# A change to a kernel

A Trainium2 kernel in raw Bass. Each change is traced through the code before it is run; then its result is given, and at the end why.

## The inputs

The reference program's inputs, by name, type and shape:

~~~text
L0_attn_x: float32 [4, 1024, 256]
L0_attn_Wqkvg: float32 [1024, 256]
L0_attn_bqkvg: float32 [1024]
L0_attn_wave_frequency: float32 [16]
L0_attn_wave_damping: float32 [16]
L0_attn_wave_phase: float32 [16]
L0_attn_field_coupling: float32 [16, 16]
L0_attn_Wout: float32 [256, 256]
L0_attn_bout: float32 [256]
L0_ffn_w_gate: float32 [704, 256]
L0_ffn_w_up: float32 [704, 256]
L0_ffn_w_down: float32 [256, 704]
L1_attn_w_qkv: float32 [256, 768]
L1_attn_w_out: float32 [256, 256]
L1_attn_b_out: float32 [256]
L1_ffn_Wr: float32 [256, 8]
L1_ffn_Wg: float32 [8, 256, 512]
L1_ffn_Wu: float32 [8, 256, 512]
L1_ffn_Wd: float32 [8, 512, 256]
L1_ffn_Sg: float32 [256, 512]
L1_ffn_Su: float32 [256, 512]
L1_ffn_Sd: float32 [512, 256]
~~~

## The kernel

This version passes the check below. Parts that the changes do not touch are left out, as marked.

~~~python
import concourse.bass as bass
from concourse import mybir
from contextlib import ExitStack
F32 = mybir.dt.float32
F32R = mybir.dt.float32r
BF16 = mybir.dt.bfloat16
U32, U16 = mybir.dt.uint32, mybir.dt.uint16
ALU = mybir.AluOpType
ACT = mybir.ActivationFunctionType
AX = mybir.AxisListType
P = 128
B, N, D = 4, 1024, 256
T = B * N
NT = T // P
TB = N // P
KD = D // P
NCH = T // 512
CH = 512
HEADS, G = 16, 512
HD = D // HEADS
LAST = G - 2
EPS = 1e-5
SCALE = D ** -0.5
TWO_PI = 6.2831850
ROUND = 12582912.0
C_ID, C_IOTA, C_CAUSAL, C_CHAN = 0, 128, 640, 896
C_HALF = 912
C_EPS = 920
C_TRI, C_ONE, C_DOWN = 928, 1056, 1184
C_END = 1192
FF = 704
FFP = 768
FT = FFP // P
E = 8
EH = 512
EW = 2 * KD * EH + EH // P * D
SLOT = 2 * EW
EARLY = 6
NE = 2 * NT + E - 1
PLACE = (0, 1, 6, 7, 4, 5, 2, 3)
NP = NT // 2
BLK = 16
BELOW_ONE = 1 - 2.0 ** -24
def wait(eng, sem, n):
    if not isinstance(n, int) or n > 0:
        eng.wait_ge(sem, n)
def live(u, first, end):
    return not isinstance(u, int) or first <= u < end
def halves(c, h):
    return c // 2 * 3 + h if isinstance(c, int) else (c - h) + (c - h) // 2 + h
def build(nc, cst, xT, x, wqkvgT, wave_cols, bias_cols, coupling_rows, woutT, bout, wgu_rows, wd_rows, wqk_T, wo_rows, bo, wr, experts, out, last=4):
    ctx = ExitStack()
    with ctx:
        place = {"at": 0, "top": 0}
        def sb(name, shape, dt=F32):
            size = 4
            for s in shape[1:]:
                size *= s
            t = nc.alloc_sbuf_tensor_at(name, shape, dt, offset=base + place["at"])
            place["at"] += (size + 31) // 32 * 32
            place["top"] = max(place["top"], place["at"])
            return t
        def sem(name):
            return ctx.enter_context(nc.semaphore(name))
        arena = ctx.enter_context(nc.sbuf_tensor("arena", [P, 206 * 1024 // 4], F32))
        base = nc.sbuf_base - 206 * 1024
        PS = ctx.enter_context(nc.psum_tensor("PS", [P, 8, 512], F32))
        X = sb("X", [P, NT, D])
        C = sb("C", [P, C_END])
        ident = C[:, C_ID:C_ID + P]
        st6 = sb("st6", [P, 8, 6])
        mv = sb("mv", [P, 8, 2])
        rstd = sb("rstd", [P, 8])
        zrow = sb("zrow", [P, D])
        kept = place["at"]
        XS = nc.dram_tensor("tokens_by_expert", [NE * P, D], F32).ap()
        YS = nc.dram_tensor("expert_outputs", [NE * P, D], F32).ap()
# ... lines 78 to 85 left out
        QG = sb("QG", [P, KD, 2, N])
        DEP = sb("DEP", [P, KD, CH])
# ... lines 88 to 103 left out
        woraw = sb("woraw", [P, KD, D])
        print("wave attention ends at", place["at"])
        place["at"] = kept
        WGh, WGl = sb("WGh", [P, 2 * KD, FFP], F32R), sb("WGl", [P, 2 * KD, FFP], F32R)
        WDh, WDl = sb("WDh", [P, FT, D], F32R), sb("WDl", [P, FT, D], F32R)
        wrow = sb("wrow", [P, 3, 2 * FFP])
        wsc, winv = sb("wsc", [P, 2 * FFP // BLK]), sb("winv", [P, 2 * FFP // BLK])
        wq1, wq2 = sb("wq1", [P, 2 * FFP]), sb("wq2", [P, 2 * FFP], BF16)
        bx, bm, bsc = sb("bx", [P, 2, 2 * D]), sb("bm", [P, 2, 2 * D], BF16), sb("bsc", [P, 2, 2 * D // BLK])
        hx, hm, hsc = sb("hx", [P, 2, 2 * FF]), sb("hm", [P, 2, 2 * FF], BF16), sb("hsc", [P, 2, 2 * FF // BLK])
        binv, hinv = sb("binv", [P, 2 * D // BLK]), sb("hinv", [P, 2 * FF // BLK])
        bq, hq = sb("bq", [P, 2 * D]), sb("hq", [P, 2, 2, FFP])
        bxh, bxl = sb("bxh", [P, 2, 2, KD, P], F32R), sb("bxl", [P, 2, 2, KD, P], F32R)
        hs, hu, hv = (sb(n, [P, 2, FF]) for n in ("hs", "hu", "hv"))
        hth, htl = sb("hth", [P, 2, FT, P], F32R), sb("htl", [P, 2, FT, P], F32R)
        bmv, brs, bnm = sb("bmv", [P, 2, 2, 2]), sb("brs", [P, 2, 2]), sb("bnm", [P, 2, 2])
        print("feed-forward ends at", place["at"])
        (ld_b, wq_a, wq_b, wt, wt_hi, wt_lo, xq_a, xq_b, xt, xt_hi, xt_lo, gu, silu, hmul, hq_a, hq_b, ht, ht_hi, ht_lo,
         down, b_sum, b_mv, b_rs, b_ln, up_, hv_used) = (sem("b_" + n) for n in (
            "ld", "wq_a", "wq_b", "wt", "wt_hi", "wt_lo", "xq_a", "xq_b", "xt", "xt_hi", "xt_lo", "gu", "silu", "hmul",
            "hq_a", "hq_b", "ht", "ht_hi", "ht_lo", "down", "sum", "mv", "rs", "ln", "up", "hv_used"))
        place["at"] = kept
        cw = sb("cw", [P, 3, KD, D])
        cwh, cwl = sb("cwh", [P, 3, KD, D], F32R), sb("cwl", [P, 3, KD, D], F32R)
        QKh, QKl = sb("QKh", [P, 2, KD, D], F32R), sb("QKl", [P, 2, KD, D], F32R)
        ob2 = sb("ob2", [P, D])
        XTh, XTl = sb("XTh", [P, 2, KD, P + CH], F32R), sb("XTl", [P, 2, KD, P + CH], F32R)
        YTh, YTl = sb("YTh", [P, 2, KD, CH], F32R), sb("YTl", [P, 2, KD, CH], F32R)
        Zh, Zl = sb("Zh", [P, 2, 5, D], F32R), sb("Zl", [P, 2, 5, D], F32R)
        xc = sb("xc", [P, 2, 4, D])
        c_xc = sem("c_xc")
        sc = sb("sc", [P, 4, D])
        sneg, ssum, sinv = (sb(n, [P, 4]) for n in ("sneg", "ssum", "sinv"))
        PTh, PTl = sb("PTh", [P, 4, D], F32R), sb("PTl", [P, 4, D], F32R)
        print("windowed attention ends at", place["at"])
# ... lines 139 to 148 left out
        gate = sb("gate", [P, 2, NT])
        of_tile = sb("of_tile", [P, NE + 1], mybir.dt.int32)
        cum_tiles = sb("cum_tiles", [P, E], mybir.dt.int32)
        heh, hel = sb("heh", [P, 2, 4, P], F32R), sb("hel", [P, 2, 4, P], F32R)
        xe = sb("xe", [P, 2, D])
        ye = sb("ye", [P, 2, D])
        print("experts end at", place["at"])
        place["at"] = kept
        dxc = sb("dxc", [P, 2, 4, D])
        DTh, DTl = sb("DTh", [P, 2, KD, CH], F32R), sb("DTl", [P, 2, KD, CH], F32R)
        Hh, Hl = sb("Hh", [P, 4, CH], F32R), sb("Hl", [P, 4, CH], F32R)
        gs, hb = sb("gs", [P, 2, EH]), sb("hb", [P, 2, EH])
        xeh, xel = sb("xeh", [P, 2, KD, P], F32R), sb("xel", [P, 2, KD, P], F32R)
        slot_at = place["at"]
        EWs = sb("EWs", [P, 2 * SLOT], F32R)
# ... lines 164 to 176 left out
        SH = sb("SH", [P, 4 * EARLY, D])
# ... lines 178 to 206 left out
        def _(sp):
# ... lines 208 to 224 left out
            if last >= 2:
                sp.wait_ge(ln_done, B)
                for i in range(2):
                    sp.dma_start(wrow[:, i], wgu_rows[:, i]).then_inc(ld_b, 16)
                sp.dma_start(wrow[:, 2], wd_rows).then_inc(ld_b, 16)
            if last >= 3:
                sp.wait_ge(b_ln, NT // 2)
                sp.dma_start(cw[:, 0:2], wqk_T).then_inc(c_ld, 16)
                sp.dma_start(cw[:, 2], wo_rows).then_inc(c_ld, 16)
                sp.dma_start(ob2[:], bo.partition_broadcast(P)).then_inc(c_ld, 16)
            if last >= 4:
                sp.dma_start(raw[:, 1], experts[E]).then_inc(d_raw, 16)
                sp.dma_start(wrr[:], wr).then_inc(d_ld, 16)
                sp.dma_start(raw[:, 0], experts[0]).then_inc(d_raws[0], 16)
                sp.wait_ge(d_shi, 1)
# ... lines 240 to 265 left out
        def _(act):
# ... lines 267 to 351 left out
            def x_high(u, par):
                act.wait_ge(xt, u + 1)
                wait(act, gu, 2 * (u - 1))
                act.activation(bxh[:, par].rearrange("p t k c -> p (t k c)"), PS[:, 4], ACT.Copy).then_inc(xt_hi, 1)
            def gate_up(t, i):
                act.wait_ge(gu, t + 1)
                wait(act, hmul, t - 1)
                act.activation(hs[:, i].rearrange("p (a c) -> p a c", a=2), PS[:, 0:2, 0:FF // 2], ACT.Silu).then_inc(silu, 1)
                act.activation(hu[:, i].rearrange("p (a c) -> p a c", a=2), PS[:, 2:4, 0:FF // 2], ACT.Copy).then_inc(up_, 1)
            def h_high(t, i):
                act.wait_ge(ht, t + 1)
                wait(act, down, t - 1)
                act.activation(hth[:, i].rearrange("p a c -> p (a c)"),
                               PS[:, 5:7].rearrange("p a c -> p (a c)")[:, 0:FFP], ACT.Copy).then_inc(ht_hi, 1)
            def normalise(v, par):
                act.wait_ge(b_rs, v + 1)
                for i in range(2):
                    last_ = act.activation(X[:, 2 * v + i], X[:, 2 * v + i], ACT.Identity, scale=brs[:, par, i:i + 1], bias=bnm[:, par, i:i + 1])
                last_.then_inc(b_ln, 1)
            def step(u, par):
                if live(u, 3, NP + 3):
                    h_high(2 * u - 5, 1)
                if live(u, 4, NP + 4):
                    normalise(u - 4, par)
                if live(u, 0, NP):
                    gate_up(2 * u, 0)
                if live(u, -1, NP - 1):
                    x_high(u + 1, 1 - par)
                if live(u, 2, NP + 2):
                    h_high(2 * u - 4, 0)
                if live(u, 0, NP):
                    gate_up(2 * u + 1, 1)
            for u in range(-1, 4):
                step(u, u % 2)
            with act.Fori(2, NP // 2 - 1) as r:
                step(2 * r, 0)
                step(2 * r + 1, 1)
            for u in range(NP - 2, NP + 4):
                step(u, u % 2)
            if last < 3:
                return
            act.wait_ge(b_ln, NT // 2)
            act.preload_act_table(ACT.Exp)
            act.wait_ge(c_ld, 48)
            act.activation(cwh[:].rearrange("p a k c -> p (a k c)"), cw[:].rearrange("p a k c -> p (a k c)"), ACT.Copy).then_inc(c_whi, 1)
            for j in range(2):
                act.wait_ge(c_wp, j + 1)
                act.activation(QKh[:, j].rearrange("p k c -> p (k c)"), PS[:, j], ACT.Copy, scale=(SCALE, 1.0)[j]).then_inc(c_whi2, 1)
            def prepare(c, h):
                act.wait_ge(c_xt, c + 1)
                act.activation(XTh[:, h, :, P:], PS[:, 0:2], ACT.Copy).then_inc(c_xhi, 1)
                if h == 1:
                    act.activation(XTh[:, 1, :, 0:P], XTh[:, 0, :, CH:].bitcast(F32), ACT.Copy).then_inc(c_xhi, 1)
                act.wait_ge(c_y, c + 1)
                act.activation(YTh[:, h], PS[:, 2:4], ACT.Copy).then_inc(c_yhi, 1)
                act.wait_ge(c_z, c + 1)
                act.activation(Zh[:, h, 1:].rearrange("p (a t) d -> p a (t d)", a=2), PS[:, 0:2], ACT.Copy).then_inc(c_zhi, 1)
                if h == 1:
                    act.activation(Zh[:, 1, 0], Zh[:, 0, 4].bitcast(F32), ACT.Copy).then_inc(c_zhi, 1)
            def attend(c, h):
                for w in range(4):
                    if w % 2 == 0:
                        act.wait_ge(c_max, 2 * c + w // 2 + 1)
                    act.activation(sc[:, w], sc[:, w], ACT.Exp, bias=sneg[:, w:w + 1], accum_out=ssum[:, w:w + 1]).then_inc(c_exp, 1)
                for w in range(2):
                    act.wait_ge(c_pt, 2 * c + w + 1)
                    wait(act, c_pv, 2 * c)
                    act.activation(PTh[:, 2 * w:2 * w + 2].rearrange("p a c -> p (a c)"), PS[:, 6 + w], ACT.Copy).then_inc(c_phi, 1)
            prepare(0, 0)
            with act.Fori(0, B - 1) as b:
                prepare(2 * b + 1, 1)
                attend(2 * b, 0)
                prepare(2 * b + 2, 0)
                attend(2 * b + 1, 1)
            if last >= 4:
                act.wait_ge(d_raw, 16)
                act.activation(SWh[:], raw[:, 1], ACT.Copy).then_inc(d_shi, 1)
                act.wait_ge(d_ld, 16)
                act.activation(wrh[:], wrr[:], ACT.Copy).then_inc(d_shi, 1)
            prepare(NCH - 1, 1)
            attend(NCH - 2, 0)
            attend(NCH - 1, 1)
            if last < 4:
                return
            def x_high(n, h, bank):
                act.wait_ge(d_xt, n + 1)
                act.activation(DTh[:, h], PS[:, bank:bank + 2], ACT.Copy).then_inc(d_xhi, 1)
# ... lines 439 to 513 left out
        def _(pool):
# ... lines 515 to 592 left out
            def step(u, par):
                if live(u, -1, NP - 1):
                    x_grid(u + 1, 1 - par)
                if live(u, 2, NP + 2):
                    h_grid(u - 2, par)
                if live(u, 0, NP):
                    hidden(u)
                if live(u, 3, NP + 3):
                    deviation(u - 3, 1 - par)
# ... lines 602 to 607 left out
                step(u, u % 2)
            if last < 3:
                return
            pool.wait_ge(b_ln, NT // 2)
            pool.memset(XTh[:, 0, :, 0:P].bitcast(F32), 0.0)
            pool.memset(XTl[:, 0, :, 0:P].bitcast(F32), 0.0).then_inc(c_bias, 1)
            pool.wait_ge(c_ld, 48)
            def bias2(c, h):
                wait(pool, c_xt, c - 1 if h else c)
                rows = X[:, bass.ds(4 * c, 4)]
                pool.tensor_tensor(xc[:, h], rows, zrow[:, :].unsqueeze(1).to_broadcast([P, 4, D]), ALU.add).then_inc(c_xc, 1)
                pool.drain()
                pool.tensor_tensor(rows, rows, ob2[:, :].unsqueeze(1).to_broadcast([P, 4, D]), ALU.add).then_inc(c_bias, 1)
            def deviation2(c):
                pool.wait_ge(c_mv, c + 1)
                pool.tensor_tensor(rstd[:, 0:4], mv[:, 0:4, 1], C[:, C_EPS:C_EPS + 4], ALU.add)
                pool.drain()
                pool.tensor_tensor(rstd[:, 0:4], rstd[:, 0:4], C[:, C_HALF:C_HALF + 4], ALU.pow).then_inc(c_rs, 1)
            bias2(0, 0)
            with pool.Fori(0, B - 1) as b:
                for h in range(2):
                    bias2(2 * b + h + 1, 1 - h)
                    deviation2(2 * b + h)
            bias2(NCH - 1, 1)
            deviation2(NCH - 2)
            deviation2(NCH - 1)
            if last < 4:
                return
            def split_expert(e):
# ... lines 637 to 687 left out
        def _(dve):
# ... lines 689 to 904 left out
            def x_low(u, par):
                dve.wait_ge(xt_hi, u + 1)
                dve.tensor_tensor(bxl[:, par].rearrange("p t k c -> p (t k c)"), PS[:, 4],
                                  bxh[:, par].rearrange("p t k c -> p (t k c)").bitcast(F32), ALU.subtract).then_inc(xt_lo, 1)
# ... lines 909 to 912 left out
            def residual(v):
                wait(dve, b_rs, v - 1)
                dve.wait_ge(down, 2 * v + 2)
                rows = X[:, bass.ds(2 * v, 2)]
                dve.tensor_tensor(rows, PS[:, 7].rearrange("p (t d) -> p t d", d=D), rows, ALU.add).then_inc(b_sum, 1)
            def statistics(v, par):
                dve.drain()
                for i in range(2):
                    dve.bn_stats(st6[:, i], X[:, 2 * v + i])
                dve.drain()
                for i in range(2):
                    last_ = dve.bn_aggr(bmv[:, par, i], st6[:, i])
                last_.then_inc(b_mv, 1)
# ... lines 926 to 947 left out
                    to_grid(*grid)
                if live(u, 3, NP + 3):
                    statistics(u - 3, 1 - par)
            for u in range(-2, 4):
                step(u, u % 2)
            with dve.Fori(2, NP // 2 - 1) as r:
                step(2 * r, 0)
                step(2 * r + 1, 1)
            for u in range(NP - 2, NP + 3):
                step(u, u % 2)
            if last < 3:
                return
            dve.wait_ge(b_ln, NP)
            dve.wait_ge(c_whi, 1)
            dve.tensor_tensor(cwl[:].rearrange("p a k c -> p (a k c)"), cw[:].rearrange("p a k c -> p (a k c)"),
                              cwh[:].rearrange("p a k c -> p (a k c)").bitcast(F32), ALU.subtract).then_inc(c_wlo, 1)
            for j in range(2):
                dve.wait_ge(c_whi2, j + 1)
                dve.scalar_tensor_tensor(QKl[:, j].rearrange("p k c -> p (k c)"), PS[:, j], (SCALE, 1.0)[j],
                                         QKh[:, j].rearrange("p k c -> p (k c)").bitcast(F32), ALU.mult, ALU.subtract).then_inc(c_wlo2, 1)
            def prepare(c, h):
                dve.wait_ge(c_xhi, halves(c, h) + 1)
                dve.tensor_tensor(XTl[:, h, :, P:], PS[:, 0:2], XTh[:, h, :, P:].bitcast(F32), ALU.subtract).then_inc(c_xlo, 1)
                if h == 1:
                    dve.tensor_copy(XTl[:, 1, :, 0:P], XTl[:, 0, :, CH:].bitcast(F32)).then_inc(c_xlo, 1)
                dve.wait_ge(c_yhi, c + 1)
                dve.tensor_tensor(YTl[:, h], PS[:, 2:4], YTh[:, h].bitcast(F32), ALU.subtract).then_inc(c_ylo, 1)
                dve.wait_ge(c_zhi, halves(c, h) + 1)
                dve.tensor_tensor(Zl[:, h, 1:].rearrange("p (a t) d -> p a (t d)", a=2), PS[:, 0:2],
                                  Zh[:, h, 1:].rearrange("p (a t) d -> p a (t d)", a=2).bitcast(F32), ALU.subtract).then_inc(c_zlo, 1)
                if h == 1:
                    dve.tensor_copy(Zl[:, 1, 0], Zl[:, 0, 4].bitcast(F32)).then_inc(c_zlo, 1)
            def attend(c, h):
                for w in range(2):
                    dve.wait_ge(c_sim, 2 * c + w + 1)
                    if w == 0:
                        wait(dve, c_pt, 2 * c)
                    dve.tensor_tensor(sc[:, 2 * w:2 * w + 2], PS[:, 4 + w].rearrange("p (a c) -> p a c", a=2),
                                      C[:, C_CAUSAL:C_CAUSAL + 2 * P].unsqueeze(1).to_broadcast([P, 2, 2 * P]), ALU.add)
                    dve.drain()
                    dve.tensor_reduce(sneg[:, 2 * w:2 * w + 2], sc[:, 2 * w:2 * w + 2], AX.X, ALU.max, negate=True).then_inc(c_max, 1)
                dve.wait_ge(c_exp, 4 * c + 4)
                dve.reciprocal(sinv[:], ssum[:])
                for w in range(2):
                    dve.wait_ge(c_phi, 2 * c + w + 1)
                    dve.tensor_tensor(PTl[:, 2 * w:2 * w + 2].rearrange("p a c -> p (a c)"), PS[:, 6 + w],
                                      PTh[:, 2 * w:2 * w + 2].rearrange("p a c -> p (a c)").bitcast(F32), ALU.subtract).then_inc(c_plo, 1)
                dve.wait_ge(c_bias, c + 2)
                for w in range(4):
                    if w % 2 == 0:
                        dve.wait_ge(c_pv, 2 * c + w // 2 + 1)
                    dve.scalar_tensor_tensor(X[:, 4 * c + w], PS[:, 4 + w // 2, (w % 2) * D:(w % 2 + 1) * D], sinv[:, w:w + 1],
                                             X[:, 4 * c + w], ALU.mult, ALU.add).then_inc(c_res, 1)
                dve.drain()
                for i in range(4):
                    dve.bn_stats(st6[:, i], X[:, 4 * c + i])
                dve.drain()
                for i in range(4):
                    last_ = dve.bn_aggr(mv[:, i], st6[:, i])
                last_.then_inc(c_mv, 1)
                dve.wait_ge(c_rs, c + 1)
                for i in range(4):
                    last_ = dve.tensor_scalar(X[:, 4 * c + i], X[:, 4 * c + i], mv[:, i, 0:1], rstd[:, i:i + 1],
                                              ALU.subtract, ALU.mult)
                last_.then_inc(c_ln, 1)
            prepare(0, 0)
            with dve.Fori(0, B - 1) as b:
                prepare(2 * b + 1, 1)
                attend(2 * b, 0)
                prepare(2 * b + 2, 0)
                attend(2 * b + 1, 1)
            if last >= 4:
                dve.wait_ge(d_shi, 2)
                dve.tensor_tensor(SWl[:], raw[:, 1], SWh[:].bitcast(F32), ALU.subtract).then_inc(d_slo, 1)
                dve.tensor_tensor(wrl[:], wrr[:], wrh[:].bitcast(F32), ALU.subtract).then_inc(d_slo, 1)
            prepare(NCH - 1, 1)
            attend(NCH - 2, 0)
            attend(NCH - 1, 1)
            if last < 4:
                return
            def copy_rows(n, c, h):
                wait(dve, d_xt, n - 1)
                dve.tensor_copy(dxc[:, h], X[:, bass.ds(4 * c, 4)]).then_inc(d_xc, 1)
            def x_low(n, h, bank):
                dve.wait_ge(d_xhi, n + 1)
                dve.tensor_tensor(DTl[:, h], PS[:, bank:bank + 2], DTh[:, h].bitcast(F32), ALU.subtract).then_inc(d_xlo, 1)
# ... lines 1034 to 1208 left out
        def _(pe):
            def three(out_, wh, wl, vh, vl, first, last_):
                pe.matmul(out_, wh, vh, start=first, stop=False)
                pe.matmul(out_, wh, vl, start=False, stop=False)
                return pe.matmul(out_, wl, vh, start=False, stop=last_)
# ... lines 1214 to 1282 left out
            def x_transpose(u):
                pe.wait_ge(xq_b, u + 1)
                wait(pe, xt_lo, u)
                for j in range(2 * KD):
                    t = pe.transpose(PS[:, 4, j * P:(j + 1) * P], bq[:, j * P:(j + 1) * P], ident)
                t.then_inc(xt, 1)
# ... lines 1289 to 1311 left out
            def step(u, par):
                if live(u, 0, NP):
                    gate_up(u, par, 0)
                if live(u, -1, NP - 1):
                    x_transpose(u + 1)
                if live(u, 3, NP + 3):
                    down_(u - 3, 1)
                if live(u, 2, NP + 2):
                    h_transpose(u - 2, par, 0)
                if live(u, 0, NP):
                    gate_up(u, par, 1)
                if live(u, 2, NP + 2):
                    down_(u - 2, 0)
                    h_transpose(u - 2, par, 1)
            for u in range(-1, 4):
                step(u, u % 2)
            with pe.Fori(2, NP // 2 - 1) as r:
                step(2 * r, 0)
                step(2 * r + 1, 1)
            for u in range(NP - 2, NP + 3):
                step(u, u % 2)
            if last < 3:
                return
            pe.wait_ge(c_wlo, 1)
            pe.wait_ge(b_sum, NP)
            for j in range(2):
                for m in range(KD):
                    for k in range(KD):
                        a = 0 if j == 0 else 1
                        r = 1 if j == 0 else 2
                        mm = three(PS[:, j, m * D:(m + 1) * D], cwh[:, a, k, m * P:(m + 1) * P], cwl[:, a, k, m * P:(m + 1) * P],
                                   cwh[:, r, k], cwl[:, r, k], k == 0, k == KD - 1)
                mm.then_inc(c_wp, 1)
            pe.wait_ge(c_wlo2, 2)
            pe.wait_ge(b_ln, NT // 2)
            pe.wait_ge(c_bias, 1)
            def prepare(c, h):
                pe.wait_ge(c_xc, c + 1)
                wait(pe, c_zlo, halves(c, h))
                for k in range(KD):
                    for w in range(4):
                        t = pe.transpose(PS[:, k, w * P:(w + 1) * P], xc[:, h, w, k * P:(k + 1) * P], ident)
                t.then_inc(c_xt, 1)
                pe.wait_ge(c_xlo, halves(c, h) + 1)
                for m in range(KD):
                    for k in range(KD):
                        mm = three(PS[:, 2 + m], QKh[:, 0, k, m * P:(m + 1) * P], QKl[:, 0, k, m * P:(m + 1) * P],
                                   XTh[:, h, k, P:], XTl[:, h, k, P:], k == 0, k == KD - 1)
                mm.then_inc(c_y, 1)
                for w in range(4):
                    for k in range(KD):
                        at = slice(P + w * P, 2 * P + w * P)
                        mm = three(PS[:, w // 2, (w % 2) * D:(w % 2 + 1) * D], XTh[:, h, k, at], XTl[:, h, k, at],
                                   QKh[:, 1, k], QKl[:, 1, k], k == 0, k == KD - 1)
                mm.then_inc(c_z, 1)
            def attend(c, h):
                pe.wait_ge(c_ylo, c + 1)
                pe.wait_ge(c_xlo, halves(c, h) + 1 + h)
                wait(pe, c_res, 4 * c)
                for w in range(4):
                    for k in range(KD):
                        mm = three(PS[:, 4 + w // 2, (w % 2) * D:(w % 2 + 1) * D], YTh[:, h, k, w * P:(w + 1) * P], YTl[:, h, k, w * P:(w + 1) * P],
                                   XTh[:, h, k, w * P:w * P + 2 * P], XTl[:, h, k, w * P:w * P + 2 * P], k == 0, k == KD - 1)
                    if w % 2:
                        mm.then_inc(c_sim, 1)
                for w in range(4):
                    pe.wait_ge(c_exp, 4 * c + w + 1)
                    wait(pe, c_plo, 2 * c)
                    for j in range(2):
                        t = pe.transpose(PS[:, 6 + w // 2, (w % 2) * D + j * P:(w % 2) * D + (j + 1) * P], sc[:, w, j * P:(j + 1) * P], ident)
                    if w % 2:
                        t.then_inc(c_pt, 1)
                pe.wait_ge(c_zlo, halves(c, h) + 1 + h)
                for w in range(4):
                    pe.wait_ge(c_plo, 2 * c + w // 2 + 1)
                    js = (1,) if h == 0 and w == 0 else (0, 1)
                    for j in js:
                        mm = three(PS[:, 4 + w // 2, (w % 2) * D:(w % 2 + 1) * D], PTh[:, w, j * P:(j + 1) * P], PTl[:, w, j * P:(j + 1) * P],
                                   Zh[:, h, w + j], Zl[:, h, w + j], j == js[0], j == 1)
                    if w % 2:
                        mm.then_inc(c_pv, 1)
            prepare(0, 0)
            with pe.Fori(0, B - 1) as b:
                prepare(2 * b + 1, 1)
                attend(2 * b, 0)
                prepare(2 * b + 2, 0)
                attend(2 * b + 1, 1)
            prepare(NCH - 1, 1)
            attend(NCH - 2, 0)
            attend(NCH - 1, 1)
            if last < 4:
                return
            pe.wait_ge(c_res, 4 * NCH)
            def x_transpose(n, h, bank):
                pe.wait_ge(d_xc, n + 1)
                wait(pe, d_xlo, n - 1 if bank or not isinstance(n, int) else n)
                for k in range(KD):
                    for w in range(4):
                        t = pe.transpose(PS[:, bank + k, w * P:(w + 1) * P], dxc[:, h, w, k * P:(k + 1) * P], ident)
                t.then_inc(d_xt, 1)
# ... lines 1412 to 1518 left out
OUT_SHAPE = (P, NT, D)
# ... lines 1520 to 1535 left out
    def by_channel(w):
        return np.ascontiguousarray(w.reshape(-1, P, w.shape[-1]).transpose(1, 0, 2))
    def expert(g, u, d):
        return np.concatenate([by_channel(w).reshape(P, -1) for w in (g, u, d)], 1)
# ... lines 1540 to 1565 left out
def unlayout(y):
    return y.transpose(1, 0, 2).reshape(B, N, D)
def kernel(**inputs):
# ... lines 1569 to 1573 left out
    args = [nc.dram_tensor(name, a.shape, mybir.dt.from_np(a.dtype), kind="ExternalInput").ap() for name, a in arrays.items()]
    y = nc.dram_tensor("y", OUT_SHAPE, F32, kind="ExternalOutput").ap()
# ... lines 1576 to 1579 left out
~~~

## The check

Each version is built for the chip and then run in the instruction-level simulator with its race detector on. The run must end, and the outputs must be finite and agree with the reference within bounds. A version can fail by a data race, a semaphore race, a deadlock, NaN or inf, wrong values, a read of memory that it has not written, or a refusal by the build. The simulator fills memory that was never written with NaN and refuses most reads of bytes that still belong to an earlier tile.

## Change 1, to the kernel above

~~~diff
--- before.py
+++ after.py
@@ -39,6 +39,7 @@
 NE = 2 * NT + E - 1
 PLACE = (0, 1, 6, 7, 4, 5, 2, 3)
 NP = NT // 2
+TOP = 141 * 1024
 BLK = 16
 BELOW_ONE = 1 - 2.0 ** -24
 def wait(eng, sem, n):
@@ -104,34 +105,43 @@
         woraw = sb("woraw", [P, KD, D])
         print("wave attention ends at", place["at"])
         place["at"] = kept
+        place["at"] = kept + 32 * 1024
         WGh, WGl = sb("WGh", [P, 2 * KD, FFP], F32R), sb("WGl", [P, 2 * KD, FFP], F32R)
         WDh, WDl = sb("WDh", [P, FT, D], F32R), sb("WDl", [P, FT, D], F32R)
-        wrow = sb("wrow", [P, 3, 2 * FFP])
-        wsc, winv = sb("wsc", [P, 2 * FFP // BLK]), sb("winv", [P, 2 * FFP // BLK])
-        wq1, wq2 = sb("wq1", [P, 2 * FFP]), sb("wq2", [P, 2 * FFP], BF16)
         bx, bm, bsc = sb("bx", [P, 2, 2 * D]), sb("bm", [P, 2, 2 * D], BF16), sb("bsc", [P, 2, 2 * D // BLK])
         hx, hm, hsc = sb("hx", [P, 2, 2 * FF]), sb("hm", [P, 2, 2 * FF], BF16), sb("hsc", [P, 2, 2 * FF // BLK])
         binv, hinv = sb("binv", [P, 2 * D // BLK]), sb("hinv", [P, 2 * FF // BLK])
         bq, hq = sb("bq", [P, 2 * D]), sb("hq", [P, 2, 2, FFP])
         bxh, bxl = sb("bxh", [P, 2, 2, KD, P], F32R), sb("bxl", [P, 2, 2, KD, P], F32R)
+        bmv, brs, bnm = sb("bmv", [P, 2, 2, 2]), sb("brs", [P, 2, 2]), sb("bnm", [P, 2, 2])
+        print("feed-forward ends at", place["at"])
+        ffn_end = place["at"]
+        place["at"] = kept
+        wrow = sb("wrow", [P, 3, 2 * FFP])
+        wsc, winv = sb("wsc", [P, 2 * FFP // BLK]), sb("winv", [P, 2 * FFP // BLK])
+        wq1, wq2 = sb("wq1", [P, 2 * FFP]), sb("wq2", [P, 2 * FFP], BF16)
+        place["at"] = kept
         hs, hu, hv = (sb(n, [P, 2, FF]) for n in ("hs", "hu", "hv"))
         hth, htl = sb("hth", [P, 2, FT, P], F32R), sb("htl", [P, 2, FT, P], F32R)
-        bmv, brs, bnm = sb("bmv", [P, 2, 2, 2]), sb("brs", [P, 2, 2]), sb("bnm", [P, 2, 2])
-        print("feed-forward ends at", place["at"])
+        place["at"] = ffn_end
         (ld_b, wq_a, wq_b, wt, wt_hi, wt_lo, xq_a, xq_b, xt, xt_hi, xt_lo, gu, silu, hmul, hq_a, hq_b, ht, ht_hi, ht_lo,
          down, b_sum, b_mv, b_rs, b_ln, up_, hv_used) = (sem("b_" + n) for n in (
             "ld", "wq_a", "wq_b", "wt", "wt_hi", "wt_lo", "xq_a", "xq_b", "xt", "xt_hi", "xt_lo", "gu", "silu", "hmul",
             "hq_a", "hq_b", "ht", "ht_hi", "ht_lo", "down", "sum", "mv", "rs", "ln", "up", "hv_used"))
-        place["at"] = kept
+        assert place["at"] <= kept + TOP
+        place["at"] = kept + TOP
         cw = sb("cw", [P, 3, KD, D])
         cwh, cwl = sb("cwh", [P, 3, KD, D], F32R), sb("cwl", [P, 3, KD, D], F32R)
         QKh, QKl = sb("QKh", [P, 2, KD, D], F32R), sb("QKl", [P, 2, KD, D], F32R)
         ob2 = sb("ob2", [P, D])
+        print("weights of the windowed attention end at", place["at"])
+        place["at"] = kept
         XTh, XTl = sb("XTh", [P, 2, KD, P + CH], F32R), sb("XTl", [P, 2, KD, P + CH], F32R)
         YTh, YTl = sb("YTh", [P, 2, KD, CH], F32R), sb("YTl", [P, 2, KD, CH], F32R)
         Zh, Zl = sb("Zh", [P, 2, 5, D], F32R), sb("Zl", [P, 2, 5, D], F32R)
         xc = sb("xc", [P, 2, 4, D])
         c_xc = sem("c_xc")
+        cmv, crs, cnm = sb("cmv", [P, 2, 4, 2]), sb("crs", [P, 2, 4]), sb("cnm", [P, 2, 4])
         sc = sb("sc", [P, 4, D])
         sneg, ssum, sinv = (sb(n, [P, 4]) for n in ("sneg", "ssum", "sinv"))
         PTh, PTl = sb("PTh", [P, 4, D], F32R), sb("PTl", [P, 4, D], F32R)
@@ -149,15 +159,15 @@
         gate = sb("gate", [P, 2, NT])
         of_tile = sb("of_tile", [P, NE + 1], mybir.dt.int32)
         cum_tiles = sb("cum_tiles", [P, E], mybir.dt.int32)
-        heh, hel = sb("heh", [P, 2, 4, P], F32R), sb("hel", [P, 2, 4, P], F32R)
         xe = sb("xe", [P, 2, D])
         ye = sb("ye", [P, 2, D])
+        Hh, Hl = sb("Hh", [P, 4, CH], F32R), sb("Hl", [P, 4, CH], F32R)
+        gs, hb = sb("gs", [P, 2, EH]), sb("hb", [P, 2, EH])
+        heh, hel = sb("heh", [P, 2, 4, P], F32R), sb("hel", [P, 2, 4, P], F32R)
         print("experts end at", place["at"])
         place["at"] = kept
         dxc = sb("dxc", [P, 2, 4, D])
         DTh, DTl = sb("DTh", [P, 2, KD, CH], F32R), sb("DTl", [P, 2, KD, CH], F32R)
-        Hh, Hl = sb("Hh", [P, 4, CH], F32R), sb("Hl", [P, 4, CH], F32R)
-        gs, hb = sb("gs", [P, 2, EH]), sb("hb", [P, 2, EH])
         xeh, xel = sb("xeh", [P, 2, KD, P], F32R), sb("xel", [P, 2, KD, P], F32R)
         slot_at = place["at"]
         EWs = sb("EWs", [P, 2 * SLOT], F32R)
@@ -228,11 +238,11 @@
                     sp.dma_start(wrow[:, i], wgu_rows[:, i]).then_inc(ld_b, 16)
                 sp.dma_start(wrow[:, 2], wd_rows).then_inc(ld_b, 16)
             if last >= 3:
-                sp.wait_ge(b_ln, NT // 2)
                 sp.dma_start(cw[:, 0:2], wqk_T).then_inc(c_ld, 16)
                 sp.dma_start(cw[:, 2], wo_rows).then_inc(c_ld, 16)
                 sp.dma_start(ob2[:], bo.partition_broadcast(P)).then_inc(c_ld, 16)
             if last >= 4:
+                sp.wait_ge(b_ln, NP)
                 sp.dma_start(raw[:, 1], experts[E]).then_inc(d_raw, 16)
                 sp.dma_start(wrr[:], wr).then_inc(d_ld, 16)
                 sp.dma_start(raw[:, 0], experts[0]).then_inc(d_raws[0], 16)
@@ -381,6 +391,11 @@
                     h_high(2 * u - 4, 0)
                 if live(u, 0, NP):
                     gate_up(2 * u + 1, 1)
+            act.wait_ge(c_ld, 48)
+            act.activation(cwh[:].rearrange("p a k c -> p (a k c)"), cw[:].rearrange("p a k c -> p (a k c)"), ACT.Copy).then_inc(c_whi, 1)
+            for j in range(2):
+                act.wait_ge(c_wp, j + 1)
+                act.activation(QKh[:, j].rearrange("p k c -> p (k c)"), PS[:, j], ACT.Copy, scale=(SCALE, 1.0)[j]).then_inc(c_whi2, 1)
             for u in range(-1, 4):
                 step(u, u % 2)
             with act.Fori(2, NP // 2 - 1) as r:
@@ -390,47 +405,63 @@
                 step(u, u % 2)
             if last < 3:
                 return
-            act.wait_ge(b_ln, NT // 2)
             act.preload_act_table(ACT.Exp)
-            act.wait_ge(c_ld, 48)
-            act.activation(cwh[:].rearrange("p a k c -> p (a k c)"), cw[:].rearrange("p a k c -> p (a k c)"), ACT.Copy).then_inc(c_whi, 1)
-            for j in range(2):
-                act.wait_ge(c_wp, j + 1)
-                act.activation(QKh[:, j].rearrange("p k c -> p (k c)"), PS[:, j], ACT.Copy, scale=(SCALE, 1.0)[j]).then_inc(c_whi2, 1)
-            def prepare(c, h):
+            def x_high(c, h):
                 act.wait_ge(c_xt, c + 1)
+                wait(act, c_sim, 2 * c - 2)
                 act.activation(XTh[:, h, :, P:], PS[:, 0:2], ACT.Copy).then_inc(c_xhi, 1)
                 if h == 1:
                     act.activation(XTh[:, 1, :, 0:P], XTh[:, 0, :, CH:].bitcast(F32), ACT.Copy).then_inc(c_xhi, 1)
+            def y_high(c, h):
                 act.wait_ge(c_y, c + 1)
                 act.activation(YTh[:, h], PS[:, 2:4], ACT.Copy).then_inc(c_yhi, 1)
+            def z_high(c, h):
                 act.wait_ge(c_z, c + 1)
+                wait(act, c_pv, 2 * c - 2)
                 act.activation(Zh[:, h, 1:].rearrange("p (a t) d -> p a (t d)", a=2), PS[:, 0:2], ACT.Copy).then_inc(c_zhi, 1)
                 if h == 1:
                     act.activation(Zh[:, 1, 0], Zh[:, 0, 4].bitcast(F32), ACT.Copy).then_inc(c_zhi, 1)
-            def attend(c, h):
-                for w in range(4):
-                    if w % 2 == 0:
-                        act.wait_ge(c_max, 2 * c + w // 2 + 1)
+            def exponentials(c, j):
+                act.wait_ge(c_max, 2 * c + j + 1)
+                for w in (2 * j, 2 * j + 1):
                     act.activation(sc[:, w], sc[:, w], ACT.Exp, bias=sneg[:, w:w + 1], accum_out=ssum[:, w:w + 1]).then_inc(c_exp, 1)
-                for w in range(2):
-                    act.wait_ge(c_pt, 2 * c + w + 1)
+            def p_high(c):
+                for j in range(2):
+                    act.wait_ge(c_pt, 2 * c + j + 1)
                     wait(act, c_pv, 2 * c)
-                    act.activation(PTh[:, 2 * w:2 * w + 2].rearrange("p a c -> p (a c)"), PS[:, 6 + w], ACT.Copy).then_inc(c_phi, 1)
-            prepare(0, 0)
-            with act.Fori(0, B - 1) as b:
-                prepare(2 * b + 1, 1)
-                attend(2 * b, 0)
-                prepare(2 * b + 2, 0)
-                attend(2 * b + 1, 1)
+                    act.activation(PTh[:, 2 * j:2 * j + 2].rearrange("p a c -> p (a c)"), PS[:, 6 + j], ACT.Copy).then_inc(c_phi, 1)
+            def normalise(c, h):
+                act.wait_ge(c_rs, c + 1)
+                for i in range(4):
+                    last_ = act.activation(X[:, 4 * c + i], X[:, 4 * c + i], ACT.Identity, scale=crs[:, h, i:i + 1], bias=cnm[:, h, i:i + 1])
+                last_.then_inc(c_ln, 1)
+            def step(c, h):
+                if live(c, 0, NCH):
+                    exponentials(c, 0)
+                if live(c, -2, NCH - 2):
+                    x_high(c + 2, h)
+                if live(c, 0, NCH):
+                    exponentials(c, 1)
+                if live(c, -1, NCH - 1):
+                    y_high(c + 1, 1 - h)
+                if live(c, 0, NCH):
+                    p_high(c)
+                if live(c, -1, NCH - 1):
+                    z_high(c + 1, 1 - h)
+                if live(c, 1, NCH + 1):
+                    normalise(c - 1, 1 - h)
+            for c in range(-2, 2):
+                step(c, c % 2)
+            with act.Fori(1, B - 1) as b:
+                for h in range(2):
+                    step(2 * b + h, h)
             if last >= 4:
                 act.wait_ge(d_raw, 16)
                 act.activation(SWh[:], raw[:, 1], ACT.Copy).then_inc(d_shi, 1)
                 act.wait_ge(d_ld, 16)
                 act.activation(wrh[:], wrr[:], ACT.Copy).then_inc(d_shi, 1)
-            prepare(NCH - 1, 1)
-            attend(NCH - 2, 0)
-            attend(NCH - 1, 1)
+            for c in range(NCH - 2, NCH + 1):
+                step(c, c % 2)
             if last < 4:
                 return
             def x_high(n, h, bank):
@@ -608,29 +639,37 @@
                 step(u, u % 2)
             if last < 3:
                 return
-            pool.wait_ge(b_ln, NT // 2)
+            pool.wait_ge(b_ln, NP)
             pool.memset(XTh[:, 0, :, 0:P].bitcast(F32), 0.0)
             pool.memset(XTl[:, 0, :, 0:P].bitcast(F32), 0.0).then_inc(c_bias, 1)
             pool.wait_ge(c_ld, 48)
-            def bias2(c, h):
-                wait(pool, c_xt, c - 1 if h else c)
+            def copy_rows(c, h):
+                wait(pool, c_xt, c - 1)
                 rows = X[:, bass.ds(4 * c, 4)]
                 pool.tensor_tensor(xc[:, h], rows, zrow[:, :].unsqueeze(1).to_broadcast([P, 4, D]), ALU.add).then_inc(c_xc, 1)
                 pool.drain()
                 pool.tensor_tensor(rows, rows, ob2[:, :].unsqueeze(1).to_broadcast([P, 4, D]), ALU.add).then_inc(c_bias, 1)
-            def deviation2(c):
+            def deviation2(c, h):
                 pool.wait_ge(c_mv, c + 1)
-                pool.tensor_tensor(rstd[:, 0:4], mv[:, 0:4, 1], C[:, C_EPS:C_EPS + 4], ALU.add)
+                wait(pool, c_ln, c - 1)
+                pool.tensor_tensor(crs[:, h], cmv[:, h, :, 1], C[:, C_EPS:C_EPS + 4], ALU.add)
+                pool.tensor_tensor(cnm[:, h], zrow[:, 0:4], cmv[:, h, :, 0], ALU.subtract)
                 pool.drain()
-                pool.tensor_tensor(rstd[:, 0:4], rstd[:, 0:4], C[:, C_HALF:C_HALF + 4], ALU.pow).then_inc(c_rs, 1)
-            bias2(0, 0)
-            with pool.Fori(0, B - 1) as b:
+                pool.tensor_tensor(crs[:, h], crs[:, h], C[:, C_HALF:C_HALF + 4], ALU.pow)
+                pool.drain()
+                pool.tensor_tensor(cnm[:, h], cnm[:, h], crs[:, h], ALU.mult).then_inc(c_rs, 1)
+            def step(c, h):
+                if live(c, -2, NCH - 2):
+                    copy_rows(c + 2, h)
+                if live(c, 1, NCH + 1):
+                    deviation2(c - 1, 1 - h)
+            for c in range(-2, 2):
+                step(c, c % 2)
+            with pool.Fori(1, B - 1) as b:
                 for h in range(2):
-                    bias2(2 * b + h + 1, 1 - h)
-                    deviation2(2 * b + h)
-            bias2(NCH - 1, 1)
-            deviation2(NCH - 2)
-            deviation2(NCH - 1)
+                    step(2 * b + h, h)
+            for c in range(NCH - 2, NCH + 1):
+                step(c, c % 2)
             if last < 4:
                 return
             def split_expert(e):
@@ -948,6 +987,13 @@
                     to_grid(*grid)
                 if live(u, 3, NP + 3):
                     statistics(u - 3, 1 - par)
+            dve.wait_ge(c_whi, 1)
+            dve.tensor_tensor(cwl[:].rearrange("p a k c -> p (a k c)"), cw[:].rearrange("p a k c -> p (a k c)"),
+                              cwh[:].rearrange("p a k c -> p (a k c)").bitcast(F32), ALU.subtract).then_inc(c_wlo, 1)
+            for j in range(2):
+                dve.wait_ge(c_whi2, j + 1)
+                dve.scalar_tensor_tensor(QKl[:, j].rearrange("p k c -> p (k c)"), PS[:, j], (SCALE, 1.0)[j],
+                                         QKh[:, j].rearrange("p k c -> p (k c)").bitcast(F32), ALU.mult, ALU.subtract).then_inc(c_wlo2, 1)
             for u in range(-2, 4):
                 step(u, u % 2)
             with dve.Fori(2, NP // 2 - 1) as r:
@@ -957,27 +1003,28 @@
                 step(u, u % 2)
             if last < 3:
                 return
-            dve.wait_ge(b_ln, NP)
-            dve.wait_ge(c_whi, 1)
-            dve.tensor_tensor(cwl[:].rearrange("p a k c -> p (a k c)"), cw[:].rearrange("p a k c -> p (a k c)"),
-                              cwh[:].rearrange("p a k c -> p (a k c)").bitcast(F32), ALU.subtract).then_inc(c_wlo, 1)
-            for j in range(2):
-                dve.wait_ge(c_whi2, j + 1)
-                dve.scalar_tensor_tensor(QKl[:, j].rearrange("p k c -> p (k c)"), PS[:, j], (SCALE, 1.0)[j],
-                                         QKh[:, j].rearrange("p k c -> p (k c)").bitcast(F32), ALU.mult, ALU.subtract).then_inc(c_wlo2, 1)
-            def prepare(c, h):
+            def x_low(c, h):
                 dve.wait_ge(c_xhi, halves(c, h) + 1)
                 dve.tensor_tensor(XTl[:, h, :, P:], PS[:, 0:2], XTh[:, h, :, P:].bitcast(F32), ALU.subtract).then_inc(c_xlo, 1)
                 if h == 1:
                     dve.tensor_copy(XTl[:, 1, :, 0:P], XTl[:, 0, :, CH:].bitcast(F32)).then_inc(c_xlo, 1)
+            def y_low(c, h):
                 dve.wait_ge(c_yhi, c + 1)
                 dve.tensor_tensor(YTl[:, h], PS[:, 2:4], YTh[:, h].bitcast(F32), ALU.subtract).then_inc(c_ylo, 1)
+            def z_low(c, h):
                 dve.wait_ge(c_zhi, halves(c, h) + 1)
                 dve.tensor_tensor(Zl[:, h, 1:].rearrange("p (a t) d -> p a (t d)", a=2), PS[:, 0:2],
                                   Zh[:, h, 1:].rearrange("p (a t) d -> p a (t d)", a=2).bitcast(F32), ALU.subtract).then_inc(c_zlo, 1)
                 if h == 1:
                     dve.tensor_copy(Zl[:, 1, 0], Zl[:, 0, 4].bitcast(F32)).then_inc(c_zlo, 1)
-            def attend(c, h):
+            def residual(c):
+                dve.wait_ge(c_bias, c + 2)
+                for w in range(4):
+                    if w % 2 == 0:
+                        dve.wait_ge(c_pv, 2 * c + w // 2 + 1)
+                    dve.scalar_tensor_tensor(X[:, 4 * c + w], PS[:, 2 + w // 2, (w % 2) * D:(w % 2 + 1) * D], sinv[:, w:w + 1],
+                                             X[:, 4 * c + w], ALU.mult, ALU.add).then_inc(c_res, 1)
+            def masked(c):
                 for w in range(2):
                     dve.wait_ge(c_sim, 2 * c + w + 1)
                     if w == 0:
@@ -986,43 +1033,49 @@
                                       C[:, C_CAUSAL:C_CAUSAL + 2 * P].unsqueeze(1).to_broadcast([P, 2, 2 * P]), ALU.add)
                     dve.drain()
                     dve.tensor_reduce(sneg[:, 2 * w:2 * w + 2], sc[:, 2 * w:2 * w + 2], AX.X, ALU.max, negate=True).then_inc(c_max, 1)
+            def p_low(c):
                 dve.wait_ge(c_exp, 4 * c + 4)
                 dve.reciprocal(sinv[:], ssum[:])
                 for w in range(2):
                     dve.wait_ge(c_phi, 2 * c + w + 1)
                     dve.tensor_tensor(PTl[:, 2 * w:2 * w + 2].rearrange("p a c -> p (a c)"), PS[:, 6 + w],
                                       PTh[:, 2 * w:2 * w + 2].rearrange("p a c -> p (a c)").bitcast(F32), ALU.subtract).then_inc(c_plo, 1)
-                dve.wait_ge(c_bias, c + 2)
-                for w in range(4):
-                    if w % 2 == 0:
-                        dve.wait_ge(c_pv, 2 * c + w // 2 + 1)
-                    dve.scalar_tensor_tensor(X[:, 4 * c + w], PS[:, 4 + w // 2, (w % 2) * D:(w % 2 + 1) * D], sinv[:, w:w + 1],
-                                             X[:, 4 * c + w], ALU.mult, ALU.add).then_inc(c_res, 1)
-                dve.drain()
+            def statistics(c, h):
                 for i in range(4):
                     dve.bn_stats(st6[:, i], X[:, 4 * c + i])
                 dve.drain()
                 for i in range(4):
-                    last_ = dve.bn_aggr(mv[:, i], st6[:, i])
+                    last_ = dve.bn_aggr(cmv[:, h, i], st6[:, i])
                 last_.then_inc(c_mv, 1)
-                dve.wait_ge(c_rs, c + 1)
-                for i in range(4):
-                    last_ = dve.tensor_scalar(X[:, 4 * c + i], X[:, 4 * c + i], mv[:, i, 0:1], rstd[:, i:i + 1],
-                                              ALU.subtract, ALU.mult)
-                last_.then_inc(c_ln, 1)
-            prepare(0, 0)
-            with dve.Fori(0, B - 1) as b:
-                prepare(2 * b + 1, 1)
-                attend(2 * b, 0)
-                prepare(2 * b + 2, 0)
-                attend(2 * b + 1, 1)
+            def step(c, h):
+                if live(c, 1, NCH + 1):
+                    wait(dve, c_rs, c - 2)
+                    residual(c - 1)
+                if live(c, 0, NCH):
+                    masked(c)
+                else:
+                    dve.drain()
+                if live(c, 1, NCH + 1):
+                    statistics(c - 1, 1 - h)
+                if live(c, -2, NCH - 2):
+                    x_low(c + 2, h)
+                if live(c, -1, NCH - 1):
+                    y_low(c + 1, 1 - h)
+                if live(c, 0, NCH):
+                    p_low(c)
+                if live(c, -1, NCH - 1):
+                    z_low(c + 1, 1 - h)
+            for c in range(-2, 2):
+                step(c, c % 2)
+            with dve.Fori(1, B - 1) as b:
+                for h in range(2):
+                    step(2 * b + h, h)
             if last >= 4:
                 dve.wait_ge(d_shi, 2)
                 dve.tensor_tensor(SWl[:], raw[:, 1], SWh[:].bitcast(F32), ALU.subtract).then_inc(d_slo, 1)
                 dve.tensor_tensor(wrl[:], wrr[:], wrh[:].bitcast(F32), ALU.subtract).then_inc(d_slo, 1)
-            prepare(NCH - 1, 1)
-            attend(NCH - 2, 0)
-            attend(NCH - 1, 1)
+            for c in range(NCH - 2, NCH + 1):
+                step(c, c % 2)
             if last < 4:
                 return
             def copy_rows(n, c, h):
@@ -1323,6 +1376,16 @@
                 if live(u, 2, NP + 2):
                     down_(u - 2, 0)
                     h_transpose(u - 2, par, 1)
+            pe.wait_ge(c_wlo, 1)
+            for j in range(2):
+                for m in range(KD):
+                    for k in range(KD):
+                        a = 0 if j == 0 else 1
+                        r = 1 if j == 0 else 2
+                        mm = three(PS[:, j, m * D:(m + 1) * D], cwh[:, a, k, m * P:(m + 1) * P], cwl[:, a, k, m * P:(m + 1) * P],
+                                   cwh[:, r, k], cwl[:, r, k], k == 0, k == KD - 1)
+                mm.then_inc(c_wp, 1)
+            pe.wait_ge(c_wlo2, 2)
             for u in range(-1, 4):
                 step(u, u % 2)
             with pe.Fori(2, NP // 2 - 1) as r:
@@ -1332,48 +1395,47 @@
                 step(u, u % 2)
             if last < 3:
                 return
-            pe.wait_ge(c_wlo, 1)
-            pe.wait_ge(b_sum, NP)
-            for j in range(2):
-                for m in range(KD):
-                    for k in range(KD):
-                        a = 0 if j == 0 else 1
-                        r = 1 if j == 0 else 2
-                        mm = three(PS[:, j, m * D:(m + 1) * D], cwh[:, a, k, m * P:(m + 1) * P], cwl[:, a, k, m * P:(m + 1) * P],
-                                   cwh[:, r, k], cwl[:, r, k], k == 0, k == KD - 1)
-                mm.then_inc(c_wp, 1)
-            pe.wait_ge(c_wlo2, 2)
-            pe.wait_ge(b_ln, NT // 2)
+            pe.wait_ge(b_ln, NP)
             pe.wait_ge(c_bias, 1)
-            def prepare(c, h):
+            def x_transpose(c, h):
                 pe.wait_ge(c_xc, c + 1)
-                wait(pe, c_zlo, halves(c, h))
+                if isinstance(c, int) and c == 1:
+                    pe.wait_ge(c_xlo, 1)
+                elif not isinstance(c, int) or c > 1:
+                    pe.wait_ge(c_zlo, halves(c - 1, 1 - h))
                 for k in range(KD):
                     for w in range(4):
                         t = pe.transpose(PS[:, k, w * P:(w + 1) * P], xc[:, h, w, k * P:(k + 1) * P], ident)
                 t.then_inc(c_xt, 1)
+            def queries(c, h):
                 pe.wait_ge(c_xlo, halves(c, h) + 1)
+                wait(pe, c_res, 4 * (c - 1))
                 for m in range(KD):
                     for k in range(KD):
                         mm = three(PS[:, 2 + m], QKh[:, 0, k, m * P:(m + 1) * P], QKl[:, 0, k, m * P:(m + 1) * P],
                                    XTh[:, h, k, P:], XTl[:, h, k, P:], k == 0, k == KD - 1)
                 mm.then_inc(c_y, 1)
+            def values(c, h):
+                if not isinstance(c, int) or c + 1 < NCH:
+                    pe.wait_ge(c_xlo, halves(c + 1, 1 - h) + 1)
                 for w in range(4):
                     for k in range(KD):
                         at = slice(P + w * P, 2 * P + w * P)
                         mm = three(PS[:, w // 2, (w % 2) * D:(w % 2 + 1) * D], XTh[:, h, k, at], XTl[:, h, k, at],
                                    QKh[:, 1, k], QKl[:, 1, k], k == 0, k == KD - 1)
                 mm.then_inc(c_z, 1)
-            def attend(c, h):
+            def scores(c, h):
                 pe.wait_ge(c_ylo, c + 1)
                 pe.wait_ge(c_xlo, halves(c, h) + 1 + h)
-                wait(pe, c_res, 4 * c)
                 for w in range(4):
+                    if w % 2 == 0:
+                        wait(pe, c_max, 2 * c - 1 + w // 2)
                     for k in range(KD):
                         mm = three(PS[:, 4 + w // 2, (w % 2) * D:(w % 2 + 1) * D], YTh[:, h, k, w * P:(w + 1) * P], YTl[:, h, k, w * P:(w + 1) * P],
                                    XTh[:, h, k, w * P:w * P + 2 * P], XTl[:, h, k, w * P:w * P + 2 * P], k == 0, k == KD - 1)
                     if w % 2:
                         mm.then_inc(c_sim, 1)
+            def p_transpose(c):
                 for w in range(4):
                     pe.wait_ge(c_exp, 4 * c + w + 1)
                     wait(pe, c_plo, 2 * c)
@@ -1381,24 +1443,38 @@
                         t = pe.transpose(PS[:, 6 + w // 2, (w % 2) * D + j * P:(w % 2) * D + (j + 1) * P], sc[:, w, j * P:(j + 1) * P], ident)
                     if w % 2:
                         t.then_inc(c_pt, 1)
+            def outputs(c, h):
                 pe.wait_ge(c_zlo, halves(c, h) + 1 + h)
+                if not isinstance(c, int) or c + 1 < NCH:
+                    pe.wait_ge(c_ylo, c + 2)
                 for w in range(4):
                     pe.wait_ge(c_plo, 2 * c + w // 2 + 1)
                     js = (1,) if h == 0 and w == 0 else (0, 1)
                     for j in js:
-                        mm = three(PS[:, 4 + w // 2, (w % 2) * D:(w % 2 + 1) * D], PTh[:, w, j * P:(j + 1) * P], PTl[:, w, j * P:(j + 1) * P],
+                        mm = three(PS[:, 2 + w // 2, (w % 2) * D:(w % 2 + 1) * D], PTh[:, w, j * P:(j + 1) * P], PTl[:, w, j * P:(j + 1) * P],
                                    Zh[:, h, w + j], Zl[:, h, w + j], j == js[0], j == 1)
                     if w % 2:
                         mm.then_inc(c_pv, 1)
-            prepare(0, 0)
-            with pe.Fori(0, B - 1) as b:
-                prepare(2 * b + 1, 1)
-                attend(2 * b, 0)
-                prepare(2 * b + 2, 0)
-                attend(2 * b + 1, 1)
-            prepare(NCH - 1, 1)
-            attend(NCH - 2, 0)
-            attend(NCH - 1, 1)
+            def step(c, h):
+                if live(c, 0, NCH):
+                    scores(c, h)
+                if live(c, -2, NCH - 2):
+                    x_transpose(c + 2, h)
+                if live(c, -1, NCH - 1):
+                    queries(c + 1, 1 - h)
+                if live(c, 0, NCH):
+                    p_transpose(c)
+                if live(c, -1, NCH - 1):
+                    values(c + 1, 1 - h)
+                if live(c, 0, NCH):
+                    outputs(c, h)
+            for c in range(-2, 2):
+                step(c, c % 2)
+            with pe.Fori(1, B - 1) as b:
+                for h in range(2):
+                    step(2 * b + h, h)
+            for c in range(NCH - 2, NCH):
+                step(c, c % 2)
             if last < 4:
                 return
             pe.wait_ge(c_res, 4 * NCH)
~~~

### Trace

1. The hunks in order.
- `TOP = 141 * 1024` is a new constant.
- SBUF is re-laid. The FFN buffers start at `kept + 32 * 1024`. `wrow`…`wq2` share the first 32 KiB with `hs`…`htl`. `cw`, `cwh`, `cwl`, `QKh`, `QKl`, `ob2` move to `kept + TOP`, and the attention tiles to `kept`. `cmv`, `crs`, `cnm` are new, and `Hh`, `Hl`, `gs`, `hb`, `heh`, `hel` move.
- SP loads `cw` earlier, and `b_ln` now guards `raw`.
- ACT, DVE and PE do the QK weight product (banks 0 and 1) before the FFN loops.
- The attention becomes a pipeline: `step(c, h)` for c = -2..8 on ACT, Pool and DVE, and -2..7 on PE. Outputs move to banks 2 and 3, and normalisation moves to ACT.

2. Space. `kept` = 32768 + 4768 + 192 + 64 + 32 + 1024 = 38848. `kept + TOP` = 183232. The attention weights take 6144 + 12288 + 8192 + 1024 = 27648, ending at 210880. The arena is 210944, so 64 bytes remain.
The FFN offset is 32768 + 24576 + 12288 + 4096 + 2048 + 256 + 11264 + 5632 + 704 + 128 + 352 + 2048 + 12288 + 8192 + 96 = 116736, below 144384, so the assert holds. `wrow`…`wq2` take 28416 and `hs`…`htl` 29184, both below 32768. The placement of `SH` and `raw` is left out.

3. Is `hs` written over live `wrow` or `wq1`? ACT's first `hs` write follows `act.wait_ge(gu, t + 1)`. The PE matmuls behind it follow `pe.wait_ge(c_wlo2, 2)` and the weight transposes. The dequantise lines are left out, but gate_up needs their results, and `hth` comes two steps later still. No conflict is visible.

4. Early weight product. SP issues `cw` after `sp.wait_ge(ln_done, B)`, the wait that already guarded `wrow`. The chain is `c_ld` 48 → `c_whi` → `c_wlo` → `c_wp` → `c_whi2` → `c_wlo2`. Each engine waits only on the previous link, so there is no cycle. DVE reads bank j only after `c_whi2` j+1, so ACT and DVE never share a bank there. The bytes start at offset 141 KiB, above the FFN's 114 KiB, so QK survives the FFN.

5. Trips. NCH = 8. The prologue runs c = -2..1, `Fori(1, B - 1)` gives c = 2..5, and the tail 6..8 (PE 6, 7). In the loop every `live` bound is truly met. Symbolic `halves(c, h)` always gets a matching parity: `values(c + 1, 1 - h)` at c = 2b asks `halves(2b + 2, 0)` = 3b + 3, and its +1 is x_low's first increment for that chunk.

6. Banks 0 and 1. The order is x_T(n+1), x_low(n+1), values(n), z_low(n), x_T(n+2).
- x_T(1) waits `c_xlo` 1. x_T(2) waits `c_zlo` halves(1,1) = 1, which is z_low(0). x_T(3) waits 3, which is z_low(1) with its copy. values(0) waits `c_xlo` 2.
- Does values(7) overwrite what z_low(6) still reads, since x_T(8) does not exist? PE's queries(7) before it waits `c_res` 24, which is residual(5) in DVE step 6. z_low(6) is in DVE step 5. The Trainium skill's PSUM page gives VectorE a strict FIFO queue. Ordered.

7. Banks 2 and 3. queries(n) waits `c_res` 4(n-1), which is residual(n-2). outputs(c) waits `c_ylo` c+2, which is y_low(c+1). For c = 7 that wait is absent, but `c_plo` 15 comes from p_low(7), behind residual(6) in the same DVE step. residual reads bank 2 after `c_pv` 2c+1 while PE fills bank 3, so there is no collision.

8. Banks 4 to 7. scores(c) waits `c_max` 2c-1, then 2c: masked(c-1), half by half. p_transpose waits `c_plo` 2c. masked waits `c_pt` 2c before overwriting `sc`, and that also covers `sneg`. `ssum` is rewritten only after `c_max` of masked(c), issued behind reciprocal(c-1).

9. Parity buffers. x_high(c) waits `c_sim` 2c-2, which is scores(c-2); values(c-2) and queries(c-2) precede it on PE. z_high(c) waits `c_pv` 2c-2, which is outputs(c-2). Y is rewritten after `c_y` c+1, behind scores(c-2). `xc` is reused after `c_xt` c-1.
The h = 1 prefix copy of `XTh` carries a second `c_xhi` that DVE does not await. scores waits `c_ylo`, whose y_high follows that copy on ACT. The `Zh` prefix copy precedes the `c_exp` behind `c_plo`. Both close.

10. Same-engine hazards. residual(c-1) → bn_stats has a drain between: masked's, or `else: dve.drain()`. Reading `XTl[:, 0, :, CH:]` at c = 1 follows `c_xhi` 2, whose chain went through `c_xlo` 1. On Pool, `cnm` and `crs` are separated by two drains. On ACT, the source of the c = 1 copy is finished by the same chain. `sinv` is read after `c_pv`, downstream of p_low.

11. Statistics. cmv[1-h] is rewritten in DVE step c after `c_rs` c-2, which is deviation2(c-3), its last reader. `crs[h]` is rewritten after `c_ln` c-1, which is normalise(c-2). Scale `crs` with bias `-mean * rstd` equals the old subtract and multiply. The skill's ScalarE page lists cheap functions such as copy and identity in every table set, so Identity beside Exp needs no other table.

12. Deadlock by step c. masked(c) needs scores(c), which needs only DVE step c-1. ACT's x_high(c+2) needs x_T(c+2), which needs z_low(c) from step c-1 and Pool's copy. p_transpose follows queries and needs exponentials(c, 1), behind x_high. values(c+1) needs x_low(c+2), and outputs(c) needs p_low(c), which does not need z. normalise(c-1) needs deviation2(c-1), which needs statistics(c-1). No cycle.

13. `X` is now last written by ACT, yet phase 4 on DVE opens with `dve.tensor_copy(dxc[:, h], X[...])`, whose only printed wait is `d_xt`. Does it race with normalise? DVE's step 8 passes `c_rs` 6. deviation2(5) had waited `c_ln` 4, so chunks 0..3 are normalised. Any `x_low` of phase 4 waits `d_xhi`, which ACT raises after normalise(7) in its FIFO queue. If copies run in chunk order, copy 4 waits `d_xt` 3; x_transpose(2) waits `d_xlo` at least 1, hence `d_xhi` 1. The call order is left out, so this closes only for that order.

14. Do the expert weights overwrite `crs`/`cnm` before normalise(7)? `EWs` now runs from offset 28 KiB to 76 KiB and covers them. Its writers and waits are left out, so no race is shown. The attention tiles end just above 76 KiB, so `raw`, placed after them, is clear of them; SP's `b_ln` wait frees the FFN bytes.

15. Weighing: every printed bank and buffer reuse has a closing wait, and the tail trips that lack a neighbour close through `c_res` 24 and `c_plo` 15. The riskiest new access is DVE's phase-4 read of ACT-written `X`, closed for the first chunks by `wait(dve, c_rs, c - 2)` with `wait(pool, c_ln, c - 1)`, and later by `dve.wait_ge(d_xhi, n + 1)`. The forecast is a pass, with a remaining chance of a data race at that hand-over.

Verdict before the run: it passes the check (chance of passing: 75 in 100).

### Result

The version passed the check.

## Why change 1 passed

A near version failed with a data race:

~~~text
PsumBankConflict: PSUM bank conflict (core 0): PE WRITE(PS) and the earlier Activation READ(PS) both use PSUM bank 0, partitions 0-31, and nothing orders them: the earlier instruction is Activation instruction #281 and engine PE is only synchronized with Activation instructions through #280.
Prior Instruction I-890 : ACT Activation wait:S[c_xt]>=1 out=[dt.float32r@XTh_133_set+128:[[2560, 128], [640, 2], [1, 512]]] in=[dt.float32@PS_set:[[4096, 128], [1, 1024]], 0, 1, 0] func=ActivationFunctionType.Copy  update:S[c_xhi]++1
[cut]
~~~

From that version to this one:

~~~diff
--- before.py
+++ after.py
@@ -1400,5 +1400,8 @@
             def x_transpose(c, h):
                 pe.wait_ge(c_xc, c + 1)
-                wait(pe, c_zlo, halves(c - 1, 1 - h))
+                if isinstance(c, int) and c == 1:
+                    pe.wait_ge(c_xlo, 1)
+                elif not isinstance(c, int) or c > 1:
+                    pe.wait_ge(c_zlo, halves(c - 1, 1 - h))
                 for k in range(KD):
                     for w in range(4):
~~~

The riskiest place is the first reuse of PSUM banks 0 and 1. PE runs `x_transpose(0, 0)` in step -2. Its next write to bank 0 is `x_transpose(1, 1)` in step -1, ahead of `values(0, 0)`, so no `c_zlo` count exists yet to wait for. ACT's `x_high` of chunk 0 must read the bank first.

The near version had `wait(pe, c_zlo, halves(c - 1, 1 - h))`. For c = 1 that is `halves(0, 0)` = 0, and `wait` emits nothing for an integer that is not positive. The message fits: the earlier access is ACT's read under `wait:S[c_xt]>=1`, writing `XTh`, and PE is synchronised only through #280 while the read is #281. The PE instruction is cut; it is likely `x_transpose` of chunk 1.

The passing version has `pe.wait_ge(c_xlo, 1)` there. `c_xlo` 1 is raised by `x_low(0, 0)`, which waited `c_xhi` 1, so both readers have finished. Later chunks wait `c_zlo` 1, 3 and so on. Before the change, `prepare` asked `halves(1, 1)` = 1 for chunk 1, a real wait.

The deciding rule comes from the code (the zero skip) and the message. The PSUM page supports it: two engines on one bank and quadrant at once collide, and the hardware neither arbitrates nor stalls.

The trace in hindsight. Step 6 decided it: it ran the order of banks 0 and 1 and set `x_T(1) waits c_xlo 1` before `values(0)`, the exact line the near version lacked; step 10 used the same link again. Recounted, 210880 of 210944 bytes, `c_res` 24, `c_plo` 15 and `c_rs` 6 hold. Step 2 is false in two sizes: `sb` begins with `size = 4` whatever the dtype, so the BF16 tiles `bm`, `hm` and `wq2` are given four bytes an element. The FFN offset is 124416, not 116736, and `wrow` to `wq2` take 31488, not 28416. The 114 KiB in step 4 is therefore 121.5 KiB. Both sizes stay below their limits of 144384 and 32768, so the conclusions of steps 2 and 4 stand.

The trace named the later hand-over of `X` as riskiest rather than this first trip. Step 13 rested on the left-out call order of phase 4, step 14 on the unprinted writers of `EWs` and placement of `raw`, and step 3 on the left-out dequantise lines. The pass settles these doubts for the simulator only; a chip was not run.

To carry over. When a serial loop becomes a pipeline and a wait's count is re-indexed, evaluate it for the first chunks: a count of 0 that the helper skips leaves the first PSUM bank reuse unordered unless something else, such as another wait, orders it.
